# A change to a kernel

A Trainium2 kernel in Tile. Each change is traced through the code before it is run; then its result is given, and at the end why.

## The inputs

From the reference program:

~~~python
kernel_name = 'mk_cond_seq_d4_seqx_r4_e9a80c'
~~~

The reference program's inputs, by name, type and shape:

~~~text
x: float32 [4, 512, 288]
cond_1152: float32 [4, 288]
L0_cond_w_adaln: float32 [288, 1728]
L0_cond_b_adaln: float32 [1728]
L0_cond_w_qkv: float32 [288, 864]
L0_cond_b_qkv: float32 [864]
L0_cond_w_proj: float32 [288, 288]
L0_cond_b_proj: float32 [288]
L0_cond_w_gate: float32 [288, 4]
L0_cond_w1: float32 [4, 288, 1152]
L0_cond_b1: float32 [4, 1152]
L0_cond_w2: float32 [4, 1152, 288]
L0_cond_b2: float32 [4, 288]
L1_cond_W_qkv: float32 [288, 864]
L1_cond_b_qkv: float32 [864]
L1_cond_W_proj: float32 [288, 288]
L1_cond_b_proj: float32 [288]
L1_cond_W_fc1: float32 [288, 1152]
L1_cond_b_fc1: float32 [1152]
L1_cond_W_fc2: float32 [1152, 288]
L1_cond_b_fc2: float32 [288]
L1_cond_W_ada: float32 [288, 1728]
L1_cond_b_ada: float32 [1728]
L2_cond_P: float32 [288, 64]
L2_cond_W: float32 [2016, 288]
L2_cond_b: float32 [2016]
L3_cond_ln1_w: float32 [288]
L3_cond_ln1_b: float32 [288]
L3_cond_wq: float32 [288, 288]
L3_cond_wk: float32 [288, 288]
L3_cond_wv: float32 [288, 288]
L3_cond_wo: float32 [288, 288]
L3_cond_wo_b: float32 [288]
L3_cond_ln2_w: float32 [288]
L3_cond_ln2_b: float32 [288]
L3_cond_fc1_w: float32 [288, 1152]
L3_cond_fc1_b: float32 [1152]
L3_cond_fc2_w: float32 [1152, 288]
L3_cond_fc2_b: float32 [288]
L3_cond_ada_w: float32 [288, 1728]
L3_cond_ada_b: float32 [1728]
~~~

## The kernel

This version passes the check below. Parts that the changes do not touch are left out, as marked.

~~~python
from contextlib import ExitStack
import concourse.bass as bass
import concourse.tile as tile
from concourse import mybir
from concourse.masks import make_identity
from concourse._compat import with_exitstack
F32 = mybir.dt.float32
I32 = mybir.dt.int32
AF = mybir.ActivationFunctionType
ALU = mybir.AluOpType
AX = mybir.AxisListType
PSUM = bass.MemoryType.PSUM
B, T, C = 4, 512, 288
P = 128
NT = T // P
KC, CP = 3, 96
MC, RR = 2, 32
CR = (MC + 1) * P
H, D, DP = 16, 18, 32
NG, GH = 4, 4
HC = P // D
OR = 64
FF = 1152
NF = FF // P
FW = 3
E = 4
HB = B // 2
HT = HB * NT
SW = 256
NS = 2 * HB * T // SW + E - 1
# ... lines 31 to 36 stand in the diff
NTAYLOR = 8
WR = 256
TINY = 1e-37
@with_exitstack
def kernel_body(ctx: ExitStack, tc: tile.TileContext, a: dict, out: bass.AP):
    nc = tc.nc
    cst = ctx.enter_context(tc.tile_pool(name="cst", bufs=1))
    wt = ctx.enter_context(tc.tile_pool(name="wt", bufs=1))
    stream = ctx.enter_context(tc.tile_pool(name="stream", bufs=3))
    bgp = ctx.enter_context(tc.tile_pool(name="bgp", bufs=2))
    small = ctx.enter_context(tc.tile_pool(name="small", bufs=4))
    act = ctx.enter_context(tc.tile_pool(name="act", bufs=2))
    psum = ctx.enter_context(tc.tile_pool(name="psum", bufs=1, space=PSUM))
    banks = {"sc": 4, "de": 3}
    def bank(tag, name):
        return psum.tile([P, 512], F32, tag=tag, name=name, bufs=banks[tag])
    def misc(name):
        return bank("de", name)
    last = [None]
    def mm(*args, **kwargs):
        ins = nc.tensor.matmul(*args, **kwargs).ins
        if last[0] is not None:
            ordered(ins, last[0])
        last[0] = ins
# ... lines 61 to 68 left out
    queues = {nc.sync: "SP", nc.scalar: "ACT"}
    def take(engine, instruction):
        taken[engine] = instruction.ins
    def beside_of(engine, instruction):
        if engine in taken:
            ordered(instruction.ins, taken[engine])
    def in_turn(engine, instruction):
        beside_of(engine, instruction)
        take(engine, instruction)
    ident = cst.tile([P, P], F32, tag="ident", name="ident")
    make_identity(nc, ident)
# ... lines 80 to 83 left out
    earlier = cst.tile([P, E, E], F32, tag="earlier", name="earlier")
# ... lines 85 to 100 left out
    def counted(name, n, step, base=0, along=0):
        whole = act.tile([P, (MC + 1) * FW * P], I32, tag="rt", name=f"{name}i", bufs=1)
        nc.gpsimd.iota(
            whole[:, 0:n], pattern=[[step, n]], base=base, channel_multiplier=along
        )
        t = cst.tile([P, n], F32, tag=name, name=name)
        nc.gpsimd.tensor_copy(t, whole[:, 0:n])
        return t
    lanes = counted("lanes", P, 1)
    tiles = counted("tiles", 2 * NS1 + 1, P)
    slots = counted("slots", NS1, 1)
    fulls = counted("fulls", 2 * HB * T // SW, SW)
    rows3 = counted("rows3", FW, 1, along=FW)
    tokens = counted("tokens", 2 * HT, P, along=1)
    av = psum.tile([P, 512], F32, tag="av", name="av")
    nc.vector.memset(av, 0.0)
    maxima = []
    for n in range(2):
        m = cst.tile([P, NT, NG * DP], F32, tag=f"max{n}", name=f"max{n}")
        nc.gpsimd.memset(m, 0.0)
        maxima.append(m)
    cT = cst.tile([CP, KC, B], F32, tag="cT", name="cT")
    nc.sync.dma_start(cT, a["cT"])
    siluT = cst.tile([CP, KC, RR], F32, tag="siluT", name="siluT")
    nc.gpsimd.memset(siluT, 0.0)
    adab0 = small.tile([CP, 6, KC], F32, tag="short6", name="adab0s", bufs=1)
# ... lines 127 to 136 left out
    def full_chunks(dst, src, queue=nc.sync):
        f = 0
        while f < MC * P:
            n = min(P - f % P, CP - f % CP)
            beside_of(
                queues.get(queue),
                last_transfer(queue,
                    dst[f % P : f % P + n, f // P], src[f % CP : f % CP + n, f // CP]
# ... lines 145 to 147 left out
    def remainder(dst, src, rows, queue=nc.sync):
        for r in rows:
            beside_of(
# ... lines 151 to 156 left out
    def short_rows(dst, src, name, queue, got=None):
# ... lines 158 to 160 left out
        if not early:
            got = small.tile([CP, n, KC], F32, tag=f"short{n}", name=f"{name}s", bufs=1)
# ... lines 163 to 169 left out
    def rows_of(t, c, r, cols):
        rows = slice(0, P) if c < MC else slice(r * RR, (r + 1) * RR)
        return t[rows, c, cols]
    def runs(g):
        got = []
# ... lines 175 to 215 left out
    def matrix(t):
        return t[:, 0 : (MC + 1) * FW * P].rearrange("p (m n) -> p m n", m=MC + 1)
# ... lines 218 to 220 left out
        t = wt.tile([P, W1R], F32, tag="w1", name=f"w1_{l}_{n}", bufs=4)
        features(matrix(t), a[f"w1_{l}"][0, n])
        return t
    def second_weights(l):
        b1 = wt.tile([P, NF], F32, tag="b1", name=f"b1_{l}", bufs=2)
        w2 = []
        def part(n):
            f = slice(n * FW, (n + 1) * FW)
            w2.append(wt.tile([P, W2R], F32, tag="w2", name=f"w2_{l}_{n}", bufs=FW))
            to = w2[n][:, 0 : FW * C].rearrange("p (f c) -> p f c", c=C)
# ... lines 231 to 233 left out
        return b1, w2, [lambda n=n: part(n) for n in range(NF // FW)]
# ... lines 235 to 239 left out
    dram = ctx.enter_context(tc.tile_pool(name="dram", bufs=1, space=bass.MemoryType.DRAM))
    by_rows = [(0, 1)]
    gates, shifts, scales = {}, {}, {}
    def modulation(l):
        queue = nc.gpsimd
        bias = wt.tile([P, MC + 1, 6], F32, tag="adab", name=f"adab{l}", bufs=2)
        mod = wt.tile([P, 4, MC + 1, B], F32, tag="mod", name=f"mod{l}", bufs=2)
        gate = wt.tile([B, 2, C], F32, tag="gate", name=f"gate{l}", bufs=2)
        for i in range(2):
            gates[l, i] = dram.tile([B, C], F32, tag=f"gate{l}_{i}", name=f"gates{l}_{i}")
            if (l, i) in by_rows:
                for kept, n in ((shifts, "shift"), (scales, "scale")):
                    kept[l, i] = dram.tile([B, C], F32, tag=f"{n}{l}_{i}", name=f"{n}s{l}_{i}")
        def half(i):
            pieces, whole = [], l > 0 or i > 0
# ... lines 255 to 295 left out
            if (l, i) in by_rows:
                for q, kept in ((1, shifts[l, i]), (2, scales[l, i])):
                    r = slice(q * RR, q * RR + B)
                    for k in range(KC):
                        row = a[f"adab{l}"][:, 3 * i + q - 1, k : k + 1].rearrange("p k -> k p")
                        to = rows[r, k * CP : (k + 1) * CP]
# ... lines 302 to 327 left out
            sh, sc = mod[:, 2 * i, :, :], mod[:, 2 * i + 1, :, :]
# ... lines 329 to 345 left out
    def transposed(src, dst, name, evacuate, n=P):
        for kc in range(KC):
            yield T // 2
            ps = misc(f"{name}_{kc}")
            for t in range(NT):
                mm(
# ... lines 352 to 354 left out
                    is_transpose=True,
# ... lines 356 to 359 left out
    def moments(name, b, eps):
# ... lines 361 to 364 left out
        def step(t):
            beside_of("DVE", nc.vector.bn_stats(st[:, t, :], x[:, b * NT + t, :]))
            nc.vector.bn_aggr(mv[:, t, :], st[:, t, :])
            if t == NT - 1:
                nc.vector.tensor_scalar_add(ve, mv[:, :, 1], eps)
                ins = nc.gpsimd.tensor_tensor(rstd, ve, mhalf, ALU.pow)
# ... lines 371 to 373 left out
    def standardized(l, i, b, eps):
# ... lines 375 to 377 left out
        def scaled(t):
            def one(o, i):
# ... lines 380 to 393 left out
    def laid(xn, hT, l, i, b, mod):
        def evacuate(o, ps, kc):
            take(
                "ACT",
                nc.scalar.activation(
# ... lines 399 to 401 left out
                    bias=mod[:, 2 * i, kc, b : b + 1],
# ... lines 403 to 407 left out
        return pool.tile([P, MC + 1, T], F32, tag="hT", name=name)
# ... lines 409 to 412 left out
        row = gates[l, i][b : b + 1, :]
# ... lines 414 to 447 left out
        w, _ = dots(k, m[0:n, k:C], v[0:n, 0 : C - k], n)
# ... lines 449 to 453 left out
    def reflections():
# ... lines 455 to 464 left out
        ps = bank("de", "psback")
        nc.tensor.matmul(ps[0:RK, 0:C], lhsT=back, rhs=pT[:, 0:C], start=True, stop=True)
        nc.vector.tensor_copy(pT[:, 0:C], ps[0:RK, 0:C])
        for k in range(RK):
            n = RK - k
            def one(name):
# ... lines 471 to 474 left out
            rest, ins = dots(k, tail, tail, n)
# ... lines 476 to 492 left out
    def subspace():
        nc.gpsimd.memset(uT[0:RK], 0.0)
        nc.gpsimd.tensor_copy(uT[0:RK, 0:RK], ident[0:RK, 0:RK])
        kept = dram.tile([RK, C + 2], F32, tag="kept", name="kept")
# ... lines 497 to 514 left out
    def exponential():
        flat = dram.tile([B, RK * RK], F32, tag="flat", name="flat")
        parts, side = RK * RK // WR, 3
        bias = bgp.tile([side * RR, WR], F32, tag="rbias", name="rbias", bufs=1)
        nc.gpsimd.memset(bias, 0.0)
        for first in range(0, parts, side):
            ns = range(first, min(first + side, parts))
            pieces = []
            for q, n in enumerate(ns):
# ... lines 524 to 526 left out
                to = bias[q * RR : q * RR + B]
# ... lines 528 to 567 left out
        ps = turned_round("psup", up)
# ... lines 569 to 586 left out
        ps = turned_round("psm", m)
# ... lines 588 to 619 left out
    inside = [False]
    def tick(both=False):
# ... lines 622 to 624 left out
    def attention(l, w, mod, eps, feed, ticks, hT=None, then=None, also=()):
        name = f"a{l}"
        groups = [(b, g) for b in range(B) for g in range(NG)]
        inside[0] = True
        with ExitStack() as es:
            pool = es.enter_context(tc.tile_pool(name=name, bufs=2))
            hTs, xns, vs, qks, raws, outs, gbs = {}, {}, {}, {}, {}, {}, {}
# ... lines 632 to 738 left out
            def shift(r):
                ps = misc(f"{name}sh{r}")
                m = maxima[r % 2]
                for t in range(NT):
                    mm(
# ... lines 744 to 746 left out
                        is_transpose=True,
# ... lines 748 to 762 left out
            def collect(r):
                b, g = groups[r]
                raw = raws.pop(r)
                if g == 0:
                    for n in ("o", "r"):
                        outs[b, n] = pool.tile(
# ... lines 769 to 781 left out
            def invert(r):
# ... lines 783 to 785 left out
                one = pool.tile([GH, T], F32, tag="one", name=f"{name}one{r}", bufs=1)
# ... lines 787 to 834 left out
            def others(r):
                jobs, steps = {}, [[] for _ in range(2 * NT)]
# ... lines 837 to 867 left out
                if g == 0 and b > 1:
                    jobs["X"] = project(b - 2, 1)
                if r >= feed.loads_from and (r + 1) % feed.loads_every == 0:
                    for k in feed.loads_at:
                        if loads:
                            steps[k].append(loads.pop(0))
                for when, k, step in also:
                    if when == r:
                        steps[k].append(step)
                if r == n - 1:
                    while loads:
                        steps[6].append(loads.pop(0))
                    spaced(feed.begin())
                return jobs, feed.beside(r, jobs, pieces, spaced), steps
            def work_off(jobs, pieces):
                for one in pieces:
                    if one in jobs:
                        next(jobs[one], None)
            def places_of_first():
                for f in range(NF):
                    q = f * feed.width % T
                    if q == 0:
                        n = f * feed.width // T
                        tag = f"qk{n % 2}" if n < 4 else "p"
                        t = pool.tile([P, T], F32, tag=tag, name=f"{name}f{f}", bufs=tags[tag])
                    yield t[:, q : q + feed.width]
# ... lines 894 to 896 left out
            if hT is None:
                xns[0] = at_once(standardized(l, 0, 0, eps))
                first.insert(0, activations(0))
            else:
                hTs[0] = hT
# ... lines 902 to 904 left out
            def started(jobs):
                for kind, job in jobs.items():
                    if kind != "R":
                        next(job)
            jobs, _, steps = others(0)
            jobs["X"], jobs["Y"] = values(0, 0), values(0, 2)
            started(jobs)
            for t, pieces in enumerate(("QQQQ", "QQQQQ", "XXXXX", "YYYYY")):
# ... lines 913 to 915 left out
                work_off(jobs, pieces)
# ... lines 917 to 919 left out
            for r in range(1, n):
                jobs, pieces, steps = others(r)
                started(jobs)
                if r == NG and then is not None:
                    beside.insert(0, then)
                for k in range(gaps):
# ... lines 926 to 934 left out
                    work_off(jobs, pieces.get(k, ""))
                    if k == gaps - 1:
                        for kind, job in jobs.items():
# ... lines 938 to 940 left out
                    some = ticks if r < feed.sorts_from else ticks // 2
                    if k % 2 and (k + 3) % (gaps // some) == 0:
                        tick()
            jobs, _, steps = others(n)
            jobs["A"] = feed.activations()
            started(jobs)
            for k in range(NT + 1):
# ... lines 948 to 951 left out
                work_off(jobs, feed.last_pieces[k])
# ... lines 953 to 959 left out
            inside[0] = False
            hidden = feed.first(places_of_first())
            next(hidden)
            sums(n - 1, 2)
            sums(n - 1, 3)
            drain(hidden)
# ... lines 966 to 969 left out
            rest = feed.third()
            for _ in range(feed.ahead):
                next(rest)
            for t in range(NT // 2):
                drain(project(B - 1, t))
            drain(rest)
    def drain(work):
        for _ in work:
            pass
    def add_gated(y, g, tt, name):
        t = act.tile([P, C], F32, tag="gated", name=name, bufs=3)
        nc.vector.tensor_mul(t, y, g)
# ... lines 982 to 988 stand in the diff
        ahead = 3 * NF
        def __init__(self, name, items):
            self.name, self.items = name, items
            self.hms, self.its, self.streamed = {}, {}, 0
            self.alone = True
        def loads(self, l):
            w1, second = [], []
            self.weights = w1, second
            def first(n):
                w1.append(matrix(first_weights(l, n)))
            def rest(n):
                if n == 0:
                    b1, w2, parts = second_weights(l)
                    second.extend([b1, w2])
                    self.parts = parts
                self.parts[n]()
            parts = range(NF // FW)
            return [lambda n=n: first(n) for n in parts] + [lambda n=n: rest(n) for n in parts]
        def beside(self, r, jobs, pieces, spaced):
            return pieces
        def went(self, columns):
            self.streamed += 0 if self.alone else columns
# ... lines 1011 to 1025 stand in the diff
            for r, (i, f) in enumerate(chunks):
# ... lines 1027 to 1033 stand in the diff
                        stop=(c == MC - 1),
                    )
                    self.went(self.width)
                    yield
# ... lines 1038 to 1048 stand in the diff
                ps = bank("de", f"{self.name}o{i}_{t}")
                for f in range(NF):
                    mm(
                        ps[:, 0:C],
                        lhsT=hm[f][:, t * P : (t + 1) * P],
                        rhs=w2(f),
                        start=(f == 0),
                        stop=(f == NF - 1),
                    )
                    self.went(C)
                    if f == NF - 1:
                        self.contract(i, t, ps[:, 0:C])
                    yield
        def first(self, places):
            self.its[0] = self.ready(0)
            self.places = places
            self.hms[0] = [next(places) for _ in range(4)]
            yield from self.hidden([(0, f) for f in range(4)])
        def second(self):
            self.hms[0] += list(self.places)
            yield from self.hidden([(0, f) for f in range(4, 8)])
            yield from self.hidden([(0, 8)])
        def third(self):
            yield from self.contraction(0)
        def breathe(self):
            pass
        def others(self, pool):
            chunks = [(i, f) for i in range(1, self.items) for f in range(NF)]
            tiles = self.width // P
            jobs = []
            self.alone = False
            def run(n):
                while jobs and n > 0:
                    next(jobs[0][1])
                    self.breathe()
                    jobs[0][2] -= 1
# ... lines 1085 to 1104 stand in the diff
    class Dense(Feed):
        pace = 1000
        def __init__(self, l, mod, eps, func, store):
            super().__init__(f"f{l}", B)
            self.l, self.mod = l, mod
            self.eps, self.func, self.store = eps, func, store
            self.b2 = wt.tile([P, C], F32, tag="b2", name=f"{self.name}b2", bufs=2)
            nc.sync.dma_start(self.b2, a[f"b2_{l}"].partition_broadcast(P))
            self.hTs, self.gbs = {}, {}
# ... lines 1114 to 1116 left out
        def activations(self, b=0):
            self.hTs[b] = turned(f"{self.name}hT{b}")
            yield from laid(self.xn, self.hTs[b], self.l, 1, b, self.mod)
        def ready(self, b):
            self.gbs[b] = gate_of(self.l, 1, b)
            w1, (b1, w2) = self.weights
            def bias(f):
                return b1[:, f : f + 1]
            return self.hTs.pop(b), w1, bias, lambda f: row_of(w2, f), self.func
        def event(self, b, f):
            if b + 1 < B and f == 2:
                for step in self.begin(b + 1):
                    step()
            if b + 1 < B and f == 5:
                yield from self.activations(b + 1)
# ... lines 1132 to 1134 left out
            take("DVE", nc.vector.tensor_add(y, ps, self.b2))
            nc.vector.tensor_mul(y, y, self.gbs[b])
            nc.gpsimd.tensor_add(x[:, tt, :], x[:, tt, :], y)
            if self.store:
                nc.sync.dma_start(out[b, t * P : (t + 1) * P, :], x[:, tt, :])
        def finish(self):
            with ExitStack() as es:
# ... lines 1142 to 1148 stand in the diff
        ahead = 14
# ... lines 1150 to 1164 stand in the diff
                return [wt.tile([P] + shape, dtype, tag=f"{tag}{h}", name=f"{tag}{h}") for h in (0, 1)]
            self.rank, self.cw = pair("rank", [HT, E]), pair("cw", [HT, E])
            self.place, self.two = pair("place", [2, HT], I32), pair("two", [2, HT])
            self.wrow, self.token = pair("wrow", [NS1, FW], I32), pair("token", [2 * NS1], I32)
            self.erow = pair("erow", [NS1], I32)
            self.left = wt.tile([P, 5, E], F32, tag="left", name="left")
            self.starts = wt.tile([P, 2 * E + 1], F32, tag="starts", name="starts")
            self.listed = wt.tile([P, 2 * NS], F32, tag="listed", name="listed")
            self.routing = self.sorting()
        def loads(self, l):
            w1c = self.w1c.rearrange("(e p n) c -> e p n c", e=E, n=FW)
            got = [lambda: features(self.wg[:, :, 0:E], a["wgate"])]
            def copied(dst, src):
                got.append(lambda: nc.sync.dma_start(dst, src))
            for e in range(E):
                w1 = a[f"w1_{l}"][e].rearrange("n q k c -> q n k c")
                f = 0
                while f < MC * P:
                    n = min(P - f % P, CP - f % CP)
# ... lines 1184 to 1194 stand in the diff
        def modulated(self, b):
# ... lines 1196 to 1202 stand in the diff
                    t = (self.pool or act).tile(
                        [P, C],
                        F32,
                        tag="mrow" if self.pool else "gated",
                        name=f"{name}{n}",
                        bufs=2 if self.pool else 3,
                    )
                    row = kept[self.l, 1][b : b + 1, :]
                    beside_of("SP", nc.sync.dma_start(t, row.partition_broadcast(P)))
                    rows[n] = t
            def scaled(t):
                o, i = xm[:, t, 0:C], x[:, b * NT + t, :]
                beside_of(
                    "DVE",
                    nc.vector.scalar_tensor_tensor(
                        o, i, mv[:, t, 0:1], rows["sc"], ALU.subtract, ALU.mult
                    ),
                )
# ... lines 1221 to 1232 stand in the diff
        def ranked(self, b):
            name = f"{self.name}r{b}"
            xm, h = self.xb, b // HB
            turn = self.scratch(f"{name}T")
            whole = turn[:, 0 : MC * T].rearrange("p (m t) -> p m t", m=MC)
            rest = turn[:, MC * T : MC * T + P]
            for c in range(MC):
                ps = misc(f"{name}t{c}")
                for t in range(NT):
                    mm(
                        ps[:, t * P : (t + 1) * P],
                        lhsT=xm[:, t, c * P : (c + 1) * P],
                        rhs=ident,
                        is_transpose=True,
# ... lines 1247 to 1249 left out
                take("ACT", nc.scalar.copy(whole[:, c, :], ps))
                yield
            ps = misc(f"{name}t{MC}")
            for t in range(NT):
                mm(
                    ps[t * RR : (t + 1) * RR, 0:P],
                    lhsT=xm[:, t, MC * P : C],
                    rhs=ident,
# ... lines 1258 to 1260 left out
            take("ACT", nc.scalar.copy(rest, ps[:, 0:P]))
            yield
            ps = misc(f"{name}l")
            for c in range(MC + 1):
                for t in range(NT):
                    mm(
                        ps[t * RR : (t + 1) * RR, 0:P],
                        lhsT=rows_of(self.wg, c, t, slice(0, RR)),
                        rhs=whole[:, c, t * P : (t + 1) * P]
                        if c < MC
                        else rest[t * RR : (t + 1) * RR, :],
# ... lines 1272 to 1278 left out
            mm(ps[:, 0:P], lhsT=lT, rhs=ident, is_transpose=True, start=True, stop=True)
            lg = small.tile([P, NT, E], F32, tag="lg", name=f"{name}lg", bufs=2)
            nc.vector.tensor_copy(lg, ps[:, 0:P].rearrange("p (t e) -> p t e", e=RR)[:, :, 0:E])
            q = slice(b % HB * NT, (b % HB + 1) * NT)
            yield from choose(name, lg, self.rank[h][:, q, :], self.cw[h][:, q, :])
        def placed(self, h):
# ... lines 1285 to 1297 left out
            mm(ps[:, 0 : n + E], lhsT=ones, rhs=flat, start=True, stop=False)
            sels = sel.rearrange("p t e -> p (t e)")
            mm(ps[:, 0:n], lhsT=upper, rhs=sels, start=False, stop=True)
# ... lines 1301 to 1306 left out
            def slots_of(o, v, n):
                over = t3("over", [E, 2 * HB * T // SW])[:, :, 0:n]
                shape = [P, E, n]
                nc.vector.tensor_tensor(
                    over,
                    v.unsqueeze(2).to_broadcast(shape),
                    fulls[:, 0:n].unsqueeze(1).to_broadcast(shape),
# ... lines 1314 to 1316 left out
            def before(o, v):
                prior = t3("prior", [E, E])
                nc.vector.tensor_mul(prior, earlier, v.unsqueeze(1).to_broadcast(wide4))
# ... lines 1320 to 1323 left out
            if h == 0:
                taken, a_ = t3("taken", [E]), t3("a", [E])
                nc.vector.tensor_scalar_add(left, count, 1.0 - SW)
                slots_of(used, left, HB * T // SW)
# ... lines 1328 to 1330 left out
                nc.vector.scalar_tensor_tensor(left, taken, -float(SW), count, ALU.mult, ALU.add)
                slots_of(g, left, HB * T // SW)
                before(starts[:, 0:E], g)
                nc.vector.tensor_scalar(
                    a_, at, float(NF0), float(SW), ALU.min, ALU.mult
                )
                nc.vector.tensor_scalar_mul(b, taken, float(SW))
                nc.vector.tensor_scalar(
                    d, starts[:, 0:E], float(NF0), float(SW), ALU.add, ALU.mult
# ... lines 1340 to 1343 left out
            else:
# ... lines 1345 to 1349 left out
                nc.vector.tensor_add(
                    starts[:, E : 2 * E], at, self.starts[:, 2 * E :].to_broadcast([P, E])
# ... lines 1352 to 1354 left out
            def each(v):
                return v.unsqueeze(1).to_broadcast([P, HT, E])
# ... lines 1357 to 1372 left out
            nc.vector.tensor_tensor(
                past,
                slots[:, 0:ns].unsqueeze(2).to_broadcast([P, ns, nf]),
                firsts[:, 1 : nf + 1].unsqueeze(1).to_broadcast([P, ns, nf]),
# ... lines 1377 to 1384 left out
            nc.vector.scalar_tensor_tensor(
                self.wrow[h][:, 0:ns, :],
                e.unsqueeze(2).to_broadcast([P, ns, FW]),
                float(P * FW),
                rows3.unsqueeze(1).to_broadcast([P, ns, FW]),
# ... lines 1390 to 1392 left out
            if h == 0:
                nc.vector.scalar_tensor_tensor(
                    la, starts[:, 0:E], float(SW), left, ALU.mult, ALU.add
                )
                nc.vector.scalar_tensor_tensor(lb, g, float(SW), left, ALU.mult, ALU.subtract)
# ... lines 1398 to 1400 left out
                nc.vector.tensor_sub(lk, total.to_broadcast([P, E]), lk)
                nc.vector.tensor_scalar_mul(lk, lk, float(SW))
            yield
            wide = act.tile([P, NT, CR], F32, tag="xn", name=f"{name}w", bufs=1)
# ... lines 1405 to 1408 left out
            inside = wide[:, n * (m + 1) : n * (2 * m + 1)].rearrange("p (n m) -> p n m", n=n)
            flat = two.rearrange("p j t -> p (j t)")
            nc.vector.tensor_tensor(
                past,
                flat.unsqueeze(2).to_broadcast([P, n, m + 1]),
                tiles[:, 0 : m + 1].unsqueeze(1).to_broadcast([P, n, m + 1]),
# ... lines 1415 to 1419 left out
            nc.vector.tensor_sub(inside, past[:, :, 0:m], past[:, :, 1 : m + 1])
            for j in range(2):
                o = inside[:, j * HT : (j + 1) * HT, :]
                own = tokens[:, h * HT : (h + 1) * HT]
                nc.vector.tensor_mul(o, o, own.unsqueeze(2).to_broadcast([P, HT, m]))
            def lanes_of(k):
                hot = self.scratch(f"{name}h{k}")[:, 0 : HT * P]
                hot = hot.rearrange("p (t m) -> p t m", t=HT)
                nc.vector.tensor_tensor(
                    hot,
                    lane[:, k * HT : (k + 1) * HT].unsqueeze(2).to_broadcast([P, HT, P]),
                    lanes.unsqueeze(1).to_broadcast([P, HT, P]),
# ... lines 1432 to 1435 left out
            if h == 0:
                for n in range(FW):
                    self.first_part(0, n)
                self.first_part(1, 0)
                for n in range(FW):
# ... lines 1441 to 1443 left out
            for k in range(2):
                for t in range(HT):
                    mm(
                        ps[:, 0:m],
                        lhsT=hot[:, t, :],
                        rhs=inside[:, k * HT + t, :],
# ... lines 1450 to 1456 left out
            if h == 0:
                take("DVE", nc.vector.tensor_copy(self.listed, ps[:, 0:m]))
                nc.vector.tensor_copy(self.token[0][:, 0 : 2 * NF0], self.listed[:, 0 : 2 * NF0])
            else:
                rest = self.listed[:, 2 * NF0 :]
                take("DVE", nc.vector.tensor_add(self.token[1][:, 0:k], ps[:, 0:k], rest))
                nc.vector.tensor_copy(self.token[1][:, k:], ps[:, k:m])
# ... lines 1464 to 1470 stand in the diff
            for b in range(HB):
                yield from self.ranked(b)
            yield from self.placed(0)
        def beside(self, r, jobs, pieces, spaced):
            if r == 10:
                loaded, steps = self.modulated(0)
                loaded()
# ... lines 1478 to 1489 left out
            if more:
                jobs["R"] = self.routing
# ... lines 1492 to 1498 left out
                    dst, None, table, bass.IndirectOffsetOnAxis(row, 0)
                ),
            )
        def slot(self, i):
            return (0, i) if i < NF0 else (1, i - NF0)
        def first_part(self, i, n):
# ... lines 1505 to 1512 stand in the diff
        def second_part(self, i, n):
            pool = self.pool if i % 2 else wt
            t = pool.tile([P, W2R], F32, tag="w2", name=f"{self.name}w2_{i}_{n}", bufs=FW)
            h, s = self.slot(i)
            self.gathered(t, self.w2c, self.wrow[h][:, s, n : n + 1])
            self.w2s.setdefault(i, []).append(t)
            if n == 0:
                b2 = self.b2s[i] = wt.tile([P, C], F32, tag="b2", name=f"{self.name}b2_{i}", bufs=2)
# ... lines 1521 to 1527 stand in the diff
                k = s * SW // P + t
                self.gathered(xs[:, t, :], self.xm[h], self.token[h][:, k : k + 1])
            return [lambda t=t: one(t) for t in range(SW // P)]
        def activations(self, i=0):
            xs = self.xss.pop(i)
            hT = self.hTs[i] = turned(f"{self.name}hT{i}")
            for c in range(MC + 1):
                yield
# ... lines 1536 to 1565 stand in the diff
            take("DVE", nc.vector.tensor_add(y, y, self.b2s[i]))
            for h, n in ((0, 0), (1, NF0)):
                row = (i - n) * SW + t * P
                if 0 <= row < (NS, NS1)[h] * SW:
                    take("SP", nc.sync.dma_start(self.eo[h][row : row + P, :], y))
            if t == SW // P - 1:
                self.w2s.pop(i)
                self.b2s.pop(i)
        def fetched(self, h, t):
# ... lines 1575 to 1580 left out
            if t % NT == 0:
                self.gb[t // NT] = gate_of(self.l, 1, h * HB + t // NT)
        def combined(self, h, t):
            tt = h * HT + t
            y, c, g = self.ys[:, t % 2], self.two[h][:, :, t : t + 1], self.gb[t // NT]
            def weighted(j):
                ins = nc.vector.scalar_tensor_tensor(
# ... lines 1588 to 1602 left out
        def event(self, i, f):
            for step in self.plan.pop((i, f), ()):
                step()
            return
            yield
        def finish(self, l, mod, eps, loads):
            def at(i, f, *steps):
                self.plan.setdefault((i, f), []).extend(steps)
            def piece():
                next(self.routing)
            def second_half():
                for b in range(HB, B):
                    yield from self.ranked(b)
                yield from self.placed(1)
            def combining(h, t):
                steps = []
                first = lambda: (steps.extend(self.combined(h, t)), steps[0]())
# ... lines 1620 to 1627 left out
            for n, load in enumerate(loads):
                at(NS // 2 + n, 4, load)
            def gather(i):
                self.gathers = []
                if i + 1 in (2, NF0):
                    self.gathers += self.tokens_of(i + 1)
                for n in range(FW):
                    if i < last:
                        self.gathers.append(lambda n=n: self.first_part(i + 1, n))
                    self.gathers.append(lambda n=n: self.second_part(i, n))
                self.urgent = len(self.gathers) - 1
                if i + 2 <= last and i + 2 != NF0:
                    two = []
                    self.gathers += [
                        lambda: (two.extend(self.tokens_of(i + 2)), two[0]()),
# ... lines 1643 to 1645 left out
            def gathered(left):
                while len(self.gathers) > left():
# ... lines 1648 to 1654 left out
            rest = {}
            def rows_of_batch(b):
                loaded, rest[b] = self.modulated(b)
                loaded()
            def two_of(b):
                for step in rest[b][0:2]:
                    step()
                rest[b] = rest[b][2:]
            def placed():
                while self.fine:
# ... lines 1665 to 1668 left out
            b0, b1 = (lambda: two_of(HB)), (lambda: two_of(HB + 1))
            self.fine = [
                b0, b0, b0, b0, lambda: None,
                piece, piece, lambda: both(piece, lambda: rows_of_batch(HB + 1)),
                piece, lambda: both(b1, piece), lambda: both(b1, piece),
                b1, b1, lambda: None,
# ... lines 1675 to 1769 left out
    for _ in range(2):
# ... lines 1771 to 1779 left out
    hT, also = feed.finish(1, mod, 1e-6, loads)
# ... lines 1781 to 1795 left out
    hT = turned("a3hT0")
    drain(laid(xn, hT, 3, 0, 0, mod))
# ... lines 1798 to 1808 left out
def _layout(i):
# ... lines 1810 to 1828 left out
    def mlp(l, w1, b1, w2, b2):
        w1 = w1.reshape(-1, KC, CP, NF // FW, FW * P).transpose(0, 3, 2, 1, 4)
# ... lines 1831 to 1882 left out
~~~

## The check

Each version is built for the chip and then run in the instruction-level simulator with its race detector on. The run must end, and the outputs must be finite and agree with the reference within bounds. A version can fail by a data race, a semaphore race, a deadlock, NaN or inf, wrong values, a read of memory that it has not written, or a refusal by the build. The simulator fills memory that was never written with NaN and refuses most reads of bytes that still belong to an earlier tile. Tile gives a tile its slot at its first write; tiles of one tag take their slots in the order in which the code first writes them, while other ready work may be reordered; a deadlock over slots is found when the kernel is built. The race detector takes semaphore waits and drains, with what follows from them, as order. Queue order serves between TensorE's matmuls and transposes, except in the row-tile case below; on another engine it does not order a compute instruction's write after an earlier compute instruction's read, whatever the distance. It also counts as data races, when nothing orders them, two engines on one PSUM bank and 32-partition quadrant, reads included; two matmuls from different row tiles of one tiling mode into one bank and quadrant; and two Pool instructions in which different Q7 cores both read or both write the same 16 partitions, the cores being counted from each operand's start partition. A wait on an engine's compute instruction covers its earlier compute instructions. Most reads of SBUF or PSUM bytes last written under another tensor's name are refused, padding included.

## Change 1, to the kernel above

~~~diff
--- before.py
+++ after.py
@@ -31,6 +31,7 @@
 NF0 = 2 * HB * T // SW - (E - 1)
 NS1 = 2 * B * T // SW + E - 1 - NF0
 W1R = (MC + 1) * FW * P + FW
+W1E = (MC * FW + 1) * P + FW
 W2R = FW * C
 RK = 64
 NSQ = 16
@@ -982,7 +983,7 @@
         nc.gpsimd.tensor_add(x[:, tt, :], x[:, tt, :], t)
     class Feed:
         pace, both = 1200, False
-        width = T
+        width, together = T, GH
         loads_from, loads_every, loads_at = 3, 2, (6,)
         sorts_from = B * NG
         last_pieces = ("AAAA", "XXX", "XX", "", "")
@@ -1011,15 +1012,25 @@
             if self.streamed >= self.pace:
                 self.streamed -= self.pace
                 tick(self.both)
+        def rest(self, i, f, r):
+            w1 = self.its[i][1]
+            return rows_of(w1[f // FW], MC, r, slice(f % FW * P, (f % FW + 1) * P))
         def hidden(self, chunks):
-            ps = [bank("sc", f"{self.name}h{i}_{f}") for i, f in chunks]
+            n = min(len(chunks), GH)
+            whole = [bank("sc", f"{self.name}h{i}_{f}") for i, f in chunks[0:n]]
+            if len(chunks) > n:
+                whole.append(av)
+                n += 1
+            ps = []
+            for r in range(len(chunks)):
+                q = r // n * self.width
+                ps.append(whole[r % n][:, q : q + self.width])
             for r, (i, f) in enumerate(chunks):
-                hT, w1 = self.its[i][0:2]
                 mm(
-                    ps[r][:, 0 : self.width],
-                    lhsT=rows_of(w1[f // FW], MC, r, slice(f % FW * P, (f % FW + 1) * P)),
-                    rhs=rows_of(hT, MC, r, slice(0, self.width)),
-                    start=True,
+                    ps[r],
+                    lhsT=self.rest(i, f, r % GH),
+                    rhs=rows_of(self.its[i][0], MC, r % GH, slice(0, self.width)),
+                    start=(r < n),
                     stop=False,
                 )
             yield
@@ -1027,7 +1038,7 @@
                 hT, w1, b1, _, func = self.its[i]
                 for c in range(MC):
                     mm(
-                        ps[r][:, 0 : self.width],
+                        ps[r],
                         lhsT=w1[f // FW][:, c, f % FW * P : (f % FW + 1) * P],
                         rhs=hT[:, c, 0 : self.width],
                         start=False,
@@ -1038,11 +1049,14 @@
                 take(
                     "ACT",
                     nc.scalar.activation(
-                        self.hms[i][f], ps[r][:, 0 : self.width], func, bias=b1(f)
+                        self.hms[i][f], ps[r], func, bias=b1(f)
                     ),
                 )
-            for i, f in chunks:
-                yield from self.event(i, f)
+                if self.together == NF:
+                    yield from self.event(i, f)
+            if self.together < NF:
+                for i, f in chunks:
+                    yield from self.event(i, f)
         def contraction(self, i):
             hm, w2 = self.hms.pop(i), self.its.pop(i)[3]
             for t in range(self.width // P):
@@ -1085,20 +1099,24 @@
                     n -= 1
                     if jobs[0][2] == 0:
                         jobs.pop(0)
-            for k in range(0, len(chunks), 4):
-                for i, f in chunks[k : k + 4]:
+            for k in range(0, len(chunks), self.together):
+                group = chunks[k : k + self.together]
+                for i, f in group:
                     if f == 0:
                         while jobs and jobs[0][0] <= i - 2:
                             run(1)
                         self.its[i] = self.ready(i)
                         hm = pool.tile([P, NF, self.width], F32, tag="hm", name=f"{self.name}hm{i}")
                         self.hms[i] = [hm[:, n, :] for n in range(NF)]
-                for _ in self.hidden(chunks[k : k + 4]):
+                for _ in self.hidden(group):
                     self.breathe()
-                for i, f in chunks[k : k + 4]:
+                for i, f in group:
                     if f == NF - 1:
                         jobs.append([i, self.contraction(i), tiles * NF])
-                if jobs:
+                if self.together == NF:
+                    while jobs and jobs[0][0] < group[0][0]:
+                        run(1)
+                elif jobs:
                     left = max(1, NF * (jobs[0][0] + 1) // 4 - k // 4)
                     run(-(-jobs[0][2] // left))
             run(len(chunks) * tiles)
@@ -1142,7 +1160,7 @@
                 self.others(es.enter_context(tc.tile_pool(name=self.name, bufs=2)))
     class Experts(Feed):
         pace, both = 1500, True
-        width = SW
+        width, together = SW, NF
         loads_from, loads_every, loads_at = 2, 1, (0, 2, 4, 6)
         sorts_from = 10
         last_pieces = ("XXX", "XX", "", "AAA", "")
@@ -1150,15 +1168,15 @@
         def __init__(self, l, eps):
             super().__init__(f"e{l}", NF0 + NS1)
             self.l, self.eps = l, eps
-            self.w1s, self.w2s, self.b2s, self.xss, self.hTs = {}, {}, {}, {}, {}
+            self.w1s, self.w2s, self.b2s, self.xss, self.hTs, self.rests = {}, {}, {}, {}, {}, {}
             self.wg = wt.tile([P, MC + 1, RR], F32, tag="wg", name="wg")
             nc.gpsimd.memset(self.wg, 0.0)
             self.pool, self.plan, self.gb = None, {}, {}
             def kept(tag, shape):
                 return dram.tile(shape, F32, tag=tag, name=tag)
-            self.w1c = kept("w1c", [E * P * FW, W1R])
+            self.w1c = kept("w1c", [E * P * FW, W1E])
             self.w2c = a[f"w2_{l}"].rearrange("e p (n f) c -> (e p n) (f c)", f=FW)
-            self.xm = [kept(f"xm{h}", [(h + 1) * HB * T, C]) for h in range(2)]
+            self.xm = [kept(f"xm{h}", [(h + 1) * HB * T, CR]) for h in range(2)]
             self.eo = [kept(f"eo{h}", [n * SW, C]) for h, n in enumerate((NS, NS1))]
             self.fine, self.gathers, self.since = [], [], 0
             def pair(tag, shape, dtype=F32):
@@ -1184,11 +1202,16 @@
                     c = slice(f // P * FW * P, (f // P + 1) * FW * P)
                     copied(w1c[e, f % P : f % P + n, :, c], w1[f % CP : f % CP + n, :, f // CP, :])
                     f += n
-                for r in range(P // RR):
-                    c = slice(MC * FW * P, (MC + 1) * FW * P)
-                    copied(w1c[e, r * RR : (r + 1) * RR, :, c], w1[CP - RR : CP, :, KC - 1, :])
+                def rests(r, w1=w1, e=e):
+                    for n in range(FW):
+                        j = (r - n * FW) % GH % FW
+                        nc.sync.dma_start(
+                            w1c[e, r * RR : (r + 1) * RR, n, MC * FW * P : W1E - FW],
+                            w1[CP - RR : CP, n, KC - 1, j * P : (j + 1) * P],
+                        )
+                got.extend([lambda r=r, rests=rests: rests(r) for r in range(GH)])
                 copied(
-                    w1c[e, :, :, (MC + 1) * FW * P :],
+                    w1c[e, :, :, W1E - FW :],
                     a[f"b1_{l}"][e].rearrange("p (n c) -> p n c", n=FW),
                 )
             return got
@@ -1196,7 +1219,7 @@
             name = f"{self.name}m{b}"
             mv, rstd, steps = moments(name, b, self.eps)
             xm = act.tile([P, NT, CR], F32, tag="xn", name=name, bufs=1)
-            self.xb = xm[:, :, 0:C]
+            self.xb = xm
             rows = {}
             def loaded():
                 for n, kept in (("sh", shifts), ("sc", scales)):
@@ -1221,12 +1244,16 @@
                 nc.vector.scalar_tensor_tensor(
                     o, o, rstd[:, t : t + 1], rows["sh"], ALU.mult, ALU.add
                 )
+                nc.vector.tensor_copy(
+                    xm[:, t, C:CR].rearrange("p (r f) -> p r f", f=RR),
+                    xm[:, t, MC * P : C].unsqueeze(1).to_broadcast([P, P // RR - 1, RR]),
+                )
                 if t == NT - 1:
                     h, q = b // HB, slice(b % HB * T, (b % HB + 1) * T)
                     for k in range(h, 2):
                         r = slice(h * HB * T + q.start, h * HB * T + q.stop)
                         to = self.xm[k][r, :].rearrange("(t p) c -> p t c", p=P)
-                        beside_of("SP", nc.sync.dma_start(to, xm[:, :, 0:C]))
+                        beside_of("SP", nc.sync.dma_start(to, xm))
             return loaded, steps + [lambda t=t: scaled(t) for t in range(NT)]
         def scratch(self, name):
             return act.tile([P, (MC + 1) * FW * P], F32, tag="rt", name=name, bufs=1)
@@ -1464,7 +1491,7 @@
             if h == 0:
                 xs = act.tile([P, NT, CR], F32, tag="xn", name=f"{self.name}x01", bufs=1)
                 for i in range(2):
-                    for one in self.tokens_of(i, xs[:, 2 * i : 2 * i + 2, 0:C]):
+                    for one in self.tokens_of(i, xs[:, 2 * i : 2 * i + 2, :]):
                         one()
             yield
         def sorting(self):
@@ -1505,8 +1532,12 @@
             inside = i == 0 or i % 2 == 1 or n == 0
             pool = wt if inside else self.pool
             t = pool.tile(
-                [P, W1R], F32, tag="w1", name=f"{self.name}w1_{i}_{n}", bufs=4 if inside else 2
-            )
+                [P, W1R if inside else W1E],
+                F32,
+                tag="w1",
+                name=f"{self.name}w1_{i}_{n}",
+                bufs=4 if inside else 2,
+            )[:, 0:W1E]
             h, s = self.slot(i)
             self.gathered(t, self.w1c, self.wrow[h][:, s, n : n + 1])
             self.w1s.setdefault(i, []).append(t)
@@ -1521,7 +1552,7 @@
                 self.gathered(b2, a[f"b2_{self.l}"], self.erow[h][:, s : s + 1])
         def tokens_of(self, i, xs=None):
             if xs is None:
-                xs = self.pool.tile([P, SW // P, C], F32, tag="xs", name=f"{self.name}xs{i}")
+                xs = self.pool.tile([P, SW // P, CR], F32, tag="xs", name=f"{self.name}xs{i}")
             h, s = self.slot(i)
             self.xss[i] = xs
             def one(t):
@@ -1536,30 +1567,30 @@
                 ps = misc(f"{self.name}xt{i}_{c}")
                 for t in range(SW // P):
                     q = slice(t * P, (t + 1) * P)
-                    outs = [(slice(0, P), slice(c * P, (c + 1) * P))]
-                    if c == MC:
-                        outs = [
-                            (slice(r * RR, (r + 1) * RR), slice(MC * P, C)) for r in range(P // RR)
-                        ]
-                    for o, f in outs:
-                        mm(
-                            ps[o, q],
-                            lhsT=xs[:, t, f],
-                            rhs=ident,
-                            is_transpose=c < MC,
-                            start=True,
-                            stop=True,
-                        )
+                    f = slice(c * P, (c + 1) * P)
+                    mm(
+                        ps[:, q],
+                        lhsT=xs[:, t, f],
+                        rhs=ident,
+                        is_transpose=True,
+                        start=True,
+                        stop=True,
+                    )
                 take("ACT", nc.scalar.copy(hT[:, c, 0:SW], ps[:, 0:SW]))
         def begin(self, b=0):
             return []
         def ready(self, i):
             w1, w2 = self.w1s.pop(i), self.w2s.setdefault(i, [])
             def bias(f):
-                n = (MC + 1) * FW * P + f % FW
+                n = W1E - FW + f % FW
                 return w1[f // FW][:, n : n + 1]
-            parts = [matrix(t) for t in w1]
+            parts = [
+                t[:, 0 : MC * FW * P].rearrange("p (m n) -> p m n", m=MC) for t in w1
+            ]
+            self.rests[i] = w1
             return self.hTs.pop(i), parts, bias, lambda f: row_of(w2, f), AF.Gelu_apprx_tanh
+        def rest(self, i, f, r):
+            return self.rests[i][f // FW][r * RR : (r + 1) * RR, MC * FW * P : W1E - FW]
         def contract(self, i, t, ps):
             y = act.tile([P, C], F32, tag="gated", name=f"{self.name}r{i}_{t}", bufs=3)
             take("ACT", nc.scalar.copy(y, ps))
~~~

### Trace

**Step 1. The diff, hunk by hunk.**
- `W1E = (MC * FW + 1) * P + FW` = 7·128 + 3 = 899; `W1R` stays 1155.
- `together`: GH = 4 by default, NF = 9 for `Experts`.
- `hidden` allocates up to four `sc` banks, adds `av` for a longer group, places chunk r at bank `r % n`, half `r // n`. Its first matmuls use row group `r % GH` and `start=(r < n)`.
- The main matmuls and the activation use `ps[r]`; events move into the loop for the nine-chunk form.
- `others` steps by `self.together` and finishes older contractions after each group.
- DRAM `w1c` has row width 899; `xm` has row width CR = 384.
- `rests` stores one 128-column block per row group and n, at columns 768:896; b1 moves to 896:899.
- `modulated` fills columns 288:384 with `tensor_copy` and stores all of `xm`.
- `tokens_of`, `first_part`, `activations`, `ready` and `rest` follow the new widths. `activations` now transposes three full blocks.

**Step 2. Are all bytes of a `w1c` row written, and with the right block?** The unchanged copies cover 0:768. `rests` covers 768:896 for r = 0..3 and n = 0..2, each destination [32, 128] against source `w1[64:96, n, 2, j*P:(j+1)*P]`, also [32, 128]. The last copy covers 896:899.

The selection is `j = (r - n * FW) % GH % FW`. Chunk f = 3n + j is to be found in row group f % 4.
- n = 0: r = 0, 1, 2 give j = 0, 1, 2, for f = 0, 1, 2.
- n = 1: f = 3 at r = 3 gives 0; f = 4 at r = 0 gives (−3) % 4 = 1; f = 5 at r = 1 gives 2.
- n = 2: f = 6 at r = 2 gives 0; f = 7 at r = 3 gives 1; f = 8 at r = 0 gives 2.

The three remaining entries are unused but written. In `first` and `second` the groups are 0..3, 4..7 and 8 alone, and r again equals f % 4. The weight layout is consistent.

**Step 3. Are the widened token rows sound?** `xm[:, t, C:CR]` seen as `(r f)` with f = 32 is [128, 3, 32]. Its source is columns 256:288 broadcast three times, so columns 256:384 hold four copies. The `tensor_copy` follows the write of `o` on VectorE, where Tile tracks the read-after-write. The DMA then stores 384 columns into rows of 384, and `xs` is [P, 2, 384].

In `activations`, c = 2 transposes columns 256:384, so PSUM rows 32r..32r+31 all hold features 256..287. That is the replication which `rows_of(..., MC, r % GH, ...)` expects. Operands are [128, 128] in SBUF, legal for the transpose.

**Step 4. Space and indices.** `xs` grows by 2·96·4 = 768 B per buffer. The pool's `w1` shrinks by 256·4 = 1024 B per buffer. Both have two, so the sum falls. The `wt` slots keep shape `W1R` and are sliced `[:, 0:W1E]`. The bias column is 896 + f % 3, at most 898. Everything is within range.

**Step 5. Where do the nine chunks land?** Each group in `Experts.others` holds all nine f of one item, as 9 divides the step. So `n = min(9, 4)` = 4, `whole.append(av)` makes n = 5, and width is 256:
- r = 0: bank 0, columns 0:256, row group 0, start True.
- r = 1, 2, 3: banks 1, 2, 3, row groups 1, 2, 3, start True.
- r = 4: `av`, columns 0:256, row group 0, start True.
- r = 5: bank 0, columns 256:512, row group 5 % 4 = 1, start False.
- r = 6: bank 1, columns 256:512, row group 2.
- r = 7: bank 2, row group 3. r = 8: bank 3, row group 0.

The accumulation flags make sense: start at r = 0 clears the bits of the whole bank, so r = 5 overwrites its columns, provided r = 5 comes after r = 0. All this depends on the order of r = 0 and r = 5.

**Step 6. What orders r = 0 against r = 5?** Both have K = 32 and M = 128, so both are in one tiling mode, and both write all four quadrants of bank 0. Row group 0 issues r = 0 and row group 1 issues r = 5. The PSUM page of the Trainium skill says that different row tiles cannot access one bank at the same time and that software has to synchronise them; disjoint columns do not help, as it measures the collision error or silently wrong sums.

Only r = 1..4 stand between, themselves row-tile matmuls into other banks. The 128-row matmuls come after the `yield` that ends this loop. No ACT read lies between either: the first `nc.scalar.activation` follows the main matmuls of r = 0.

The lines of `mm` give `ordered(ins, last[0])`. The body of `ordered` is left out, but the printed uses tie instructions to an earlier one on the same engine, as in `beside_of`. An issue order on TensorE's queue does not serve across row tiles. Tile gives two TensorE instructions on one tile queue order only. Waits of r = 5 on the gather of `w1[1]` concern a DMA and say nothing about r = 0 finishing.

**Step 7. Was it so before?** The removed lines used one bank per r with r in 0..3, so each row group had a bank to itself. The new map pairs r and r + 5, whose row groups always differ by one: 0/1, 1/2, 2/3, 3/0. Four such pairs arise for every item from 1 on.

**Step 8. Remaining places.** ACT's read of `ps[0]` and the later main matmuls of r = 5 share bank 0, but Tile serialises two engines on a bank within one tensor. `av` is written here under its own name; what later attention reads of it is left out. In `others`, contractions older than the group are finished before the next group, and the `jobs[0][0] <= i - 2` guard remains for the two `hm` buffers. `breathe` and the gather schedule of `Experts` are left out, so nothing is concluded from them.

**Step 9. Weighing.** The layout, widths and flags close. The row-tile pair r = 0 and r = 5 in bank 0 follows from printed lines and arises in every nine-chunk group, before any value is compared. The reservation is the unseen body of `ordered`, should it carry a true completion wait. The forecast is a data race on a PSUM bank between matmuls of different row tiles.

Verdict before the run: it fails with a data race (chance of passing: 13 in 100).

### Result

The version failed with a data race.

~~~text
PsumBankConflict: PSUM bank conflict (core 0): PE WRITE(e0h1_0_4305) and the earlier PE WRITE(e0h1_0_4305) both use PSUM bank 7, partitions 0-31, and nothing orders them: the earlier instruction is PE instruction #1287 and engine PE is only synchronized with PE instructions through #1286. PSUM collision: two Tensor Engine matmuls from different row tiles (stationary operands at SBUF partitions 0 and 32, tiling mode 32x128) write the same PSUM bank quadrant (partitions 0-127 and 0-127) without ordering. The PE array runs different row tiles of one tiling mode concurrently; on trn2 this is NRT error 1004 (PSUM_COLLISION) at 4 or more fp32 columns per matmul and silently wrong sums at 1-2 columns.
Prior Instruction I-4309 :  PE Matmult wait:S[Activation_49]>=347 out=[dt.float32@e0h1_0_4305_set:[[512, 128], [1, 256]]] in=[dt.float32@e0hT1_4291_set+1024:[[1536, 32], [1, 256]], dt.float32@e0w1_1_0_3808_set+768:[[1155, 32], [1, 128]]] start_tensor_calc=True stop_tensor_calc=False tile_size=(32, 128) tile_position=(0, 0) 
Current Instruction I-4314 :  PE Matmult out=[dt.float32@e0h1_0_4305_set+256:[[512, 128], [1, 256]]] in=[dt.float32@e0hT1_4291_set+50176:[[1536, 32], [1, 256]], dt.float32@e0w1_1_1_4274_set+37728:[[1155, 32], [1, 128]]] start_tensor_calc=False stop_tensor_calc=False tile_size=(32, 128) tile_position=(32, 0) 
~~~

## Trying a fix

Steps 5 to 7 found it. PE #1287, I-4309, is r = 0 at row position 0; I-4314, at position 32 and column 256, is r = 5, both on bank 7. Chunks sharing a bank need one row group, or a wait or an explicit drain between them; the first is taken here: r and r + 4, with r = 8 alone in `av`.

~~~diff
--- before.py
+++ after.py
@@ -1019,11 +1019,10 @@
             n = min(len(chunks), GH)
             whole = [bank("sc", f"{self.name}h{i}_{f}") for i, f in chunks[0:n]]
-            if len(chunks) > n:
+            if len(chunks) > 2 * n:
                 whole.append(av)
-                n += 1
             ps = []
             for r in range(len(chunks)):
-                q = r // n * self.width
-                ps.append(whole[r % n][:, q : q + self.width])
+                k, q = (r % n, r // n * self.width) if r < 2 * n else (n, 0)
+                ps.append(whole[k][:, q : q + self.width])
             for r, (i, f) in enumerate(chunks):
                 mm(
@@ -1031,5 +1030,5 @@
                     lhsT=self.rest(i, f, r % GH),
                     rhs=rows_of(self.its[i][0], MC, r % GH, slice(0, self.width)),
-                    start=(r < n),
+                    start=(r < n or r == 2 * n),
                     stop=False,
                 )
~~~

Banks 0 to 3 now hold the pairs 0/4, 1/5, 2/6 and 3/7, each in one row group, where queue order serves. `av` holds only r = 8, which starts its own group. The weight blocks still sit at r % 4, and no space total changes. The run stopped at item 1, so a later fault may be hidden: the gather schedule, or what attention expects in the unwritten rows of `av`. Chance of passing: 82 in 100.

The patched version stopped with an error in the simulator.

~~~text
RuntimeError: I-4353: start=False matmul into e0h1_0_4305 outside an open accumulation group in that PSUM bank (none started, already stopped, or the data belongs to another group): missing start=True?
~~~

### A second try, on top of the first

The race of change 1 is gone, and a fault of flags that it hid now shows; the pairing kept that fault. `e0h1_0` is bank 0 of item 1, shared by chunks 0 and 4. Chunk 0 opens the group with start=True, and chunk 4 joins it with start=False. Chunk 0's second 128-row matmul then has `stop=(c == MC - 1)` true and closes the group, so chunk 4's first 128-row matmul, very likely I-4353, finds none open. The change set this off by putting two chunks with separate stops into one group. Each half needs a group of its own, opened once the other is closed. Starting chunks 4 to 8 after chunk 3's activation supplies that without reading an open group; chunk 8 stays in `av`.

~~~diff
--- before.py
+++ after.py
@@ -1025,15 +1025,20 @@
                 k, q = (r % n, r // n * self.width) if r < 2 * n else (n, 0)
                 ps.append(whole[k][:, q : q + self.width])
-            for r, (i, f) in enumerate(chunks):
-                mm(
-                    ps[r],
-                    lhsT=self.rest(i, f, r % GH),
-                    rhs=rows_of(self.its[i][0], MC, r % GH, slice(0, self.width)),
-                    start=(r < n or r == 2 * n),
-                    stop=False,
-                )
+            def opened(first, end):
+                for r in range(first, end):
+                    i, f = chunks[r]
+                    mm(
+                        ps[r],
+                        lhsT=self.rest(i, f, r % GH),
+                        rhs=rows_of(self.its[i][0], MC, r % GH, slice(0, self.width)),
+                        start=True,
+                        stop=False,
+                    )
+            opened(0, n)
             yield
             for r, (i, f) in enumerate(chunks):
                 hT, w1, b1, _, func = self.its[i]
+                if r == n:
+                    opened(n, len(chunks))
                 for c in range(MC):
                     mm(
~~~

Chunks 0 to 3 stop and are read before chunks 4 to 7 start in the same banks. A start clears only bits, and the finished halves have been read by then. The pairs still share a row group, and slots, widths and yields are unchanged; groups of at most four behave as before. Left-out code is the remaining risk: the events and gathers between chunks, and what later attention expects of `av`. Chance of passing: 83 in 100.

The patched version passed the check.

The run confirms that both refusals are gone; it was not made on a chip. The patch cures the fault, keeping nine chunks and five banks. Given up is the single burst of first matmuls: the starts of chunks 4 to 8 now stand in the code behind chunk 3's activation and events. That is a later place than chunk 4 needs: its bank is free once chunk 0's activation has read it. The regrouping alone was refused; the late start alone was not run. The second try's "Each half needs a group of its own" is too strict: one shared group whose stop stands on the last matmul of both chunks also meets the rule for start=False.

## Why change 1 failed

The rule for the race stands in the message and in the Trainium skill's PSUM page: queue order does not serve between different row tiles of one tiling mode in one bank and quadrant, and disjoint columns do not help. Before the change each of up to four chunks had its own bank.

Pairing r with r + 4 removes the race, because each pair has one row group and queue order then suffices; it is not enough for the check. The second rule is the simulator's: for matmuls such as these, which write all four quadrants, start=False needs an open accumulation group in the bank, and a stop closes it for the whole bank. Two chunks in one bank meet it with one group with its stop on the last matmul of both, or with two groups one after the other. The same page measures that the stop flag has no observable effect on hardware. By its rules the first try's chunk 4 would find its bits cleared by chunk 0's start, overwrite its columns and then accumulate, so the second refusal is not shown to be a fault on the chip. The regrouping cures the race; the late start answers the simulator's rule.

The page measures error 1004 on the chip at four or more columns per matmul when row-tile writes overlap in time, and here there are 256 columns; whether r = 0 still writes when r = 5 starts, with r = 1..4 between them, is not shown.

The trace in hindsight. Step 6 decided the race, on the placement worked out in step 5. Recounted, W1E = 899, the `rests` selection, the four mismatched pairs and the 768 and 1024 bytes all hold.

Step 6 left open whether the unseen `ordered` makes a completion wait; the result settles that it gives none here, since PE is synchronised only through #1286.

Step 5's "The accumulation flags make sense" and step 9's claim that the flags close looked at the starts and not at the stops. The starts do suffice by the page's account of the chip, but not for the check. The run of the first try shows the gap: each chunk carried its own stop, though two shared one group. The first race had hidden this. The patched version passed, so nothing in the remarks on `av` and `breathe`, which rested on left-out lines, was contradicted.

To carry over. When several row-tiled matmuls are packed into halves of PSUM banks, compute bank and row group for each index: row-tile matmuls of two chunks in one tiling mode that write the same bank and quadrant must be on the same row tile, or a real wait or an explicit drain must stand between them. Then follow the start and the stop of each bank's group through both chunks.
